# A change to a kernel

A Trainium2 kernel in raw Bass. Each change is traced through the code before it is run; then its result is given, and at the end why.

## The inputs

From the reference program:

~~~python
kernel_name = 'mk_seq_postln_d1_jaxref_r8_ae1b4d'
_drawn_inputs = setup_inputs
def setup_inputs(seed: int=0):
    np.random.seed(seed)
    _w = jnp.asarray
    def _L0_attn_setup():
        import jax, jax.numpy as jnp
        import numpy as np
        D_MODEL = 256
        H = 16
        D_K = D_MODEL // H
        key = jax.random.key(seed)
        ks = jax.random.split(key, 9)
        b, n, d = (2, 256, D_MODEL)
        s = 1.0 / np.sqrt(d)
        return {'x': jax.random.normal(ks[0], (b, n, d), jnp.float32), 'Wq': jax.random.normal(ks[1], (d, d), jnp.float32) * s, 'bq': jax.random.normal(ks[2], (d,), jnp.float32) * 0.01, 'Wk': jax.random.normal(ks[3], (d, d), jnp.float32) * s, 'bk': jax.random.normal(ks[4], (d,), jnp.float32) * 0.01, 'Wv': jax.random.normal(ks[5], (d, d), jnp.float32) * s, 'bv': jax.random.normal(ks[6], (d,), jnp.float32) * 0.01, 'Wo': jax.random.normal(ks[7], (d, d), jnp.float32) * s, 'bo': jax.random.normal(ks[8], (d,), jnp.float32) * 0.01}
    _L0_attn_in = _L0_attn_setup()
    def _L0_ffn_setup():
        import jax, jax.numpy as jnp
        import numpy as np
        B, S, H = (1, 128, 256)
        F = 128
        E = 16
        K = 2
        NS = 1
        ROUTE_SCALE = 1.0
        key = jax.random.key(seed)
        ks = jax.random.split(key, 8)
        def w(k, shape, fan_in):
            return jax.random.normal(k, shape, jnp.float32) * fan_in ** (-0.5)
        return {'hidden_states': jax.random.normal(ks[0], (B, S, H), jnp.float32), 'gate_w': w(ks[1], (H, E), H), 'expert_bias': jnp.zeros((E,), jnp.float32), 'shared_gate_w': w(ks[2], (H, F * NS), H), 'shared_up_w': w(ks[3], (H, F * NS), H), 'shared_down_w': w(ks[4], (F * NS, H), F * NS), 'experts_gate_up': w(ks[5], (E, H, 2 * F), H), 'experts_down': w(ks[6], (E, F, H), F)}
    _L0_ffn_in = _L0_ffn_setup()
    _d = {'L0_attn_x': _L0_attn_in['x'], 'L0_attn_Wq': _L0_attn_in['Wq'], 'L0_attn_bq': _L0_attn_in['bq'], 'L0_attn_Wk': _L0_attn_in['Wk'], 'L0_attn_bk': _L0_attn_in['bk'], 'L0_attn_Wv': _L0_attn_in['Wv'], 'L0_attn_bv': _L0_attn_in['bv'], 'L0_attn_Wo': _L0_attn_in['Wo'], 'L0_attn_bo': _L0_attn_in['bo'], 'L0_ffn_gate_w': _L0_ffn_in['gate_w'], 'L0_ffn_expert_bias': _L0_ffn_in['expert_bias'], 'L0_ffn_shared_gate_w': _L0_ffn_in['shared_gate_w'], 'L0_ffn_shared_up_w': _L0_ffn_in['shared_up_w'], 'L0_ffn_shared_down_w': _L0_ffn_in['shared_down_w'], 'L0_ffn_experts_gate_up': _L0_ffn_in['experts_gate_up'], 'L0_ffn_experts_down': _L0_ffn_in['experts_down']}
    _x0 = _d['L0_attn_x']
    _d['L0_attn_x'] = jax.random.normal(jax.random.fold_in(jax.random.key(seed), 1), (4, 1024, 256), dtype=_x0.dtype)
    del _x0
    return _d
def setup_inputs(seed=0):
    import zlib
    import numpy as np
    out = dict(_drawn_inputs(seed))
    spreads = {'L0_ffn_expert_bias': (0.0, 0.1)}
    factors = {'L0_attn_bq': 8.0, 'L0_attn_bk': 8.0}
    for name, (base, spread) in spreads.items():
        noise = np.random.default_rng([zlib.crc32(name.encode()), seed]).standard_normal(out[name].shape)
        drawn = base * np.exp(spread * noise) if base else spread * noise
        out[name] = jnp.asarray(drawn.astype(out[name].dtype))
    for name, factor in factors.items():
        out[name] = (out[name] * factor).astype(out[name].dtype)
    return out
~~~

## The kernel

This version passes the check below. Parts that the changes do not touch are left out, as marked.

~~~python
from contextlib import ExitStack
import numpy as np
import concourse.bass as bass
from concourse import mybir
F32 = mybir.dt.float32
BF16 = mybir.dt.bfloat16
I32 = mybir.dt.int32
U32 = mybir.dt.uint32
ALU = mybir.AluOpType
ACT = mybir.ActivationFunctionType
AX = mybir.AxisListType
CONSTANTS = 6
P = 128
B, N, D = 4, 1024, 256
H, DK = 16, 16
DC = D // P
GH = 4
GROUPS = H // GH
GW = GH * DK
STEPS = B * GROUPS
CH = 512
HALVES = N // CH
CT = CH // P
NT = N // P
TILES = B * NT
E, F, TOPK = 16, 128, 2
# ... lines 27 to 43 left out
STACKS = 3
# ... lines 45 to 54 left out
    order, n, done, spent = [], 0, 0, 0
# ... lines 56 to 82 left out
def ring_before(item, first, last, second=False):
    at = RING_USERS.index(item) - len(RING)
    while at >= 0:
        if present(RING_USERS[at], first, last):
            return RING_USERS[at], 0
        at -= len(RING)
    if first:
# ... lines 90 to 102 left out
    per = len(EARLY) / (6 * EARLY_CHUNKS)
    return list(range(round(slot * per), round((slot + 1) * per)))
SECTIONS = 2
CHUNKS = B * HALVES
SEC_CHUNKS = CHUNKS // SECTIONS
SEC_TILES = TILES // SECTIONS
SEC_BLOCKS = SEC_TILES * TOPK + E
SEC_PAIRS = SEC_BLOCKS // 2
SEC_ROWS = SEC_BLOCKS * P
PAIRS = SECTIONS * SEC_PAIRS
FILLS = 4
ROW = D + 4
# ... lines 115 to 121 stand in the diff
    eng.wait_ge(sem, value)
def wait_apart(eng, sem, value, waited):
    eng.wait_ge(sem, value)
    eng.sem_inc(waited, 1)
def staggered(eng, stages, count, base=0, turns=None, until=None, beside=None):
    lag = max(b for b, _ in stages)
    def turn(t, k2, r):
        for behind, stage in stages:
            if isinstance(t, int) and not base <= t - behind < base + count:
                continue
            stage(t - behind, k2 + (r - behind) // 2, (r - behind) % 2)
    low, high = turns or (base, base + count + lag)
    start = max(base + lag + 2, low)
    start += start % 2
    end = min(base + count, high, until or high) // 2 * 2
    if start >= end:
        start = end = high
    for t in range(low, start):
        turn(t, t // 2, t % 2)
    if start < end:
        with eng.Fori(start // 2, end // 2) as j:
            turn(2 * j, j, 0)
            turn(2 * j + 1, j, 1)
    for t in range(end, high):
        turn(t, t // 2, t % 2)
        if beside is not None:
            beside(t)
def build(nc, x, xT, Wq, bq, Wk, bk, Wv, bv, Wo, bo, gate_w, expert_bias, sg_w, su_w, sd_w, gu_w, down_w, out):
    with ExitStack() as ctx:
        def sb(name, shape, dt):
            return ctx.enter_context(nc.sbuf_tensor(name, shape, dt))
        def sem(name):
            return ctx.enter_context(nc.semaphore(name))
        def dram(name, shape, dt):
            return nc.dram_tensor(name, shape, dt, kind="Internal").ap()
        qk_parts = dram("qk_parts", (2, 3, B * D, N), BF16)
        y_sorted = [dram(f"y_sorted{g}", (SEC_ROWS, ROW), F32) for g in range(SECTIONS)]
        z_back = dram("z_back", (TRASH + TRASHES * P, D), F32)
        ps = ctx.enter_context(nc.psum_tensor("ps", [P, 8, CH], F32))
        wqk = sb("wqk", [P, 2, DC, D], F32)
        wv = sb("wv", [P, DC, D], F32)
        wo = sb("wo", [P, DC, D], F32)
        bqk = sb("bqk", [P, 2, DC], F32)
        bv_all = sb("bv_all", [P, D], F32)
        bo_all = sb("bo_all", [P, D], F32)
        gate = sb("gate", [P, DC, E], F32)
        ebias = sb("ebias", [P, E], F32)
        wsg = sb("wsg", [P, DC, F], F32)
        wsu = sb("wsu", [P, DC, F], F32)
        wsd = sb("wsd", [P, D], F32)
        wgu = sb("wgu", [P, E, DC, 2 * F], F32)
        wdn = sb("wdn", [P, E, D], F32)
        ident = sb("ident", [P, P], F32)
        ident_b = sb("ident_b", [P, P], BF16)
        mask_b = sb("mask_b", [P, P], BF16)
        before_b = sb("before_b", [P, P], BF16)
        ones_b = sb("ones_b", [P, P], BF16)
        iota_e = sb("iota_e", [P, E], F32)
        iota_blk = sb("iota_blk", [P, SEC_BLOCKS], F32)
        minus_half = sb("minus_half", [P, CT], F32)
        v_home = sb("v_home", [P, TILES * ROW], F32)
        v_all = v_home[:, 0:STEPS * NT * GW].rearrange("p (a b c) -> p a b c", b=NT, c=GW)
        y_rows_all = v_home[:, :].rearrange("p (t d) -> p t d", d=ROW)
        y_all = y_rows_all[:, :, 0:D]
        y_ids = y_rows_all[:, :, D:ROW].bitcast(I32)
        a_all = sb("a_all", [P, STEPS, NT, GW], F32)
        sh_all = a_all[:, :, :, :].rearrange("p a b c -> p (a b c)").rearrange("p (t d) -> p t d", d=D)
        stacks = sb("stacks", [P, 2, 2, GH, N], BF16)
        yT_all = stacks[:, :, :, :, :].rearrange("p a b c d -> p (a b c d)").bitcast(F32) \
            .rearrange("p (c t) -> p c t", c=DC)
        work = sb("work", [P, 7168 + TRASHES * ROW], F32)
        def piece(at, *dims):
            n = int(np.prod(dims))
            v = work[:, at:at + n]
            if len(dims) == 2:
                v = v.rearrange("p (a b) -> p a b", b=dims[1])
            if len(dims) == 3:
                v = v.rearrange("p (a b c) -> p a b c", b=dims[1], c=dims[2])
            return v
# ... lines 201 to 208 left out
        third = wgu[:, :, :, :].rearrange("p e c n -> p (e c n)")[:, 0:2 * GH * N // 2].bitcast(BF16) \
            .rearrange("p (s h t) -> p s h t", s=2, h=GH)
        qs = [stacks[:, 0, 0], stacks[:, 1, 0], third[:, 0]]
        ks = [stacks[:, 0, 1], stacks[:, 1, 1], third[:, 1]]
        ones_ready = sem("ones_ready")
        vg_ready = sem("vg_ready")
        stack_loaded = [sem(f"stack_loaded{r}") for r in range(STACKS)]
        def load_stacks(sp, i, r):
            for n, (qp, kp) in enumerate(PRODUCTS):
                for s, (dst, part) in enumerate(((qs, qp), (ks, kp))):
                    sp.dma_start(dst[r][n * DK:(n + 1) * DK],
                                 qk_parts[s, part, bass.ds(i * GW, GW), :]
# ... lines 221 to 265 left out
        def copy_maxima(dve, i, qc, bank):
            dve.wait_ge(mT_ready[qc], i + 1)
            wait_count(dve, m_loaded[qc], 48 * i)
            dve.tensor_copy(mT[qc][:, :], ps[0:3 * GH, bank, :].bitcast(BF16)[:, 0:CH]).then_inc(mT_copied[qc], 1)
# ... lines 270 to 288 left out
        def load_max(sp, i, r, qc):
            sp.wait_ge(mT_copied[qc], i + 1)
            for part in range(3):
                sp.dma_start(qs[r][KS + part:KS + part + 1, :, qc * CH:(qc + 1) * CH],
                             mT[qc][part * GH:(part + 1) * GH, :]).then_inc(m_loaded[qc], 16)
        with ExitStack() as c1:
# ... lines 295 to 310 left out
            def _(sp):
                def load(c, b, half):
                    wait_count(sp, v_ready[1], c - 1)
                    sp.dma_start(xt[half], xT_v[:, :, bass.ds(c * CH, CH)]).then_inc(xt_loaded[half], 16)
                def store(c, b, half):
                    for t in range(4):
                        sp.wait_ge(lo_ready, c * 4 + t + 1)
                        sp.dma_start(
                            qk_parts[t // 2, :, bass.ds(b * D + (t % 2) * P, P), half * CH:(half + 1) * CH]
                            .rearrange("r p t -> p r t"), parts[t]).then_inc(stored[t], 16)
# ... lines 321 to 331 left out
            def _(pool):
# ... lines 333 to 337 left out
                pool.memset(minus_half[:, :], -0.5).then_inc(const_zeroed, 1)
# ... lines 339 to 353 left out
                def low(c, b, half):
# ... lines 355 to 363 left out
            def _(act):
                for i, (w, bias) in enumerate(((Wq, bq), (Wk, bk))):
                    act.dma_start(wqk[:, i], w.rearrange("(c p) n -> p c n", p=P)).then_inc(wqk_loaded[i], 16)
                    act.dma_start(bqk[:, i], bias).then_inc(bqk_loaded, 16)
# ... lines 368 to 378 left out
                def high(c, t):
                    act.wait_ge(proj_ready[t], c + 1)
                    wait_count(act, stored[t], 16 * c)
                    act.activation(parts[t][:, 0, :], ps[:, t, :], ACT.Identity,
                                   bias=bqk[:, t // 2, t % 2:t % 2 + 1]).then_inc(hi_ready, 1)
                def middle(c, t):
                    act.wait_ge(rest_ready[t], c + 1)
                    act.activation(parts[t][:, 1, :], rest[t], ACT.Copy).then_inc(mid_ready, 1)
# ... lines 387 to 430 left out
            def _(pe):
# ... lines 432 to 444 left out
                def project(c, b, half):
# ... lines 446 to 456 left out
                    for i in range(2):
# ... lines 458 to 460 left out
                        for j in range(2):
                            tt = 2 * i + j
                            for h in range(DC):
                                mm = pe.matmul(ps[:, 4 + i, j * D:(j + 1) * D],
# ... lines 465 to 467 left out
                        if isinstance(c, int):
                            early(c, 4 + i)
                staggered(pe, [(0, project)], CHUNKS, until=CHUNKS - 4)
        with ExitStack() as c2:
            probs = piece(0, PSLOTS * GH, CH)
            blank = piece(7168, TRASHES, ROW)
            SCORE_BANK, OUT_BANK = 0, 6
            blank_ready = sem("blank_ready")
            blank_stored = sem("blank_stored")
            score_ready = sem("score_ready")
            exp_done = sem("exp_done")
# ... lines 479 to 486 left out
            def _(sp):
                def step(i, r, more=True, load=True):
                    load_max(sp, i, r, 1)
                    if more:
                        if load:
                            wait_count(sp, pv_done, NU * i)
                            load_stacks(sp, i + 2, (r + 2) % STACKS)
                        load_max(sp, i + 1, (r + 1) % STACKS, 0)
                step(0, 0)
                sp.wait_ge(blank_ready, 2)
                with sp.Fori(0, FILLS) as j:
                    for q in range(STACKS):
                        step(STACKS * j + q + 1, (q + 1) % STACKS)
                        if q < SECTIONS:
                            part = SEC_ROWS // FILLS
                            for a in range(part // (P * TRASHES)):
                                sp.dma_start(y_sorted[q][bass.ds(j * part + a * P * TRASHES, P * TRASHES), :]
                                             .rearrange("(b p) d -> p b d", p=P), blank)\
                                    .then_inc(blank_stored, 16)
                step(13, 13 % STACKS)
                step(14, 14 % STACKS, load=False)
                step(15, 15 % STACKS, more=False)
                sp.wait_ge(blank_stored, 16 * SECTIONS * SEC_ROWS // (P * TRASHES))
            @blk.gpsimd
            def _(pool):
                pool.memset(vg[2][:, :, :, DK:32], 1.0).then_inc(ones_ready, 1)
                pool.memset(blank, 0.0).then_inc(blank_ready, 1)
                pool.wait_ge(blank_ready, 1)
                pool.iota(blank[:, :, D:ROW].bitcast(I32), [[P, TRASHES], [0, ROW - D]], base=TRASH,
                          channel_multiplier=1).then_inc(blank_ready, 1)
                def mask(i, u):
                    off = P * (UNITS[u][1] - CT * UNITS[u][0])
                    s = (u % PSLOTS) * GH
                    wait_apart(pool, exp_done, 2 * (NU * i + u) + 2, pool_waited)
                    blk_ = probs[:, s:s + GH, off:off + P]
                    pool.affine_select(out=blk_, in_=blk_, compare_op=ALU.is_ge, fill=0.0, base=0,
                                       pattern=[[0, GH], [1, P]], channel_multiplier=-1).then_inc(masked, 1)
                def step(i, r, more=True):
                    for u in DIAG[:CT]:
                        mask(i, u)
                    if more:
                        wait_count(pool, pv_done, NU * (i - 1))
                        values(pool, i + 1, (r + 1) % STACKS)
                    for u in DIAG[CT:]:
                        mask(i, u)
                for i in range(STACKS + 1):
                    step(i, i % STACKS)
                with pool.Fori(1, 4) as j:
                    for q in range(STACKS):
                        step(STACKS * j + q + 1, (q + 1) % STACKS)
                step(13, 13 % STACKS)
# ... lines 538 to 540 left out
            def _(act):
                def exp(i, u):
# ... lines 543 to 545 left out
                    for pair in range(2):
                        act.wait_ge(score_ready, 2 * (NU * i + u) + pair + 1)
                        act.activation(probs[:, s + 2 * pair:s + 2 * pair + 2, off:CH],
                                       ps[:, SCORE_BANK + 2 * pair:SCORE_BANK + 2 * pair + 2, off:CH],
                                       ACT.Exp, scale=float(DK) ** -0.5).then_inc(exp_done, 1)
                def copy_out(i, qc):
                    act.wait_ge(pv_done, NU * i + (CT if qc == 0 else NU))
                    wait_count(act, oT_ready, 2 * i + qc - 1)
                    act.activation(oT[qc][:, :], ps[:, OUT_BANK, :], ACT.Copy).then_inc(o_copied, 1)
                def step(i, prev=True):
                    for u in range(NU):
                        exp(i, u)
                        if u == 0 and prev:
                            copy_out(i - 1, 1)
                        if u == CT:
                            copy_out(i, 0)
# ... lines 562 to 567 left out
            def _(dve):
# ... lines 569 to 578 left out
                def step(i, first=False, last=False):
                    max_parts(dve, i, 1)
                    for item in ORDER:
                        what, n, _ = item
                        if item not in RING_USERS or not present(item, first, last):
                            continue
                        if what == "max":
                            piece_maximum(dve, i + 1, n, ring_bank(item))
                            if n == NM0 - 1:
                                max_parts(dve, i + 1, 0)
                        elif what == "turn_max":
                            copy_maxima(dve, i + 1 - n, n, ring_bank(item))
                        else:
                            normalise(i - n, n)
# ... lines 593 to 598 left out
            def _(pe):
# ... lines 600 to 640 left out
                def step(i, k3, r, first=False, last=False, second=False):
                    pe.wait_ge(vg_ready, i + 1)
                    for item in ORDER:
                        what, n, pair = item
                        if item == ("max", 0, 0) and not last:
                            pe.wait_ge(stack_loaded[(r + 1) % STACKS], 192 * (k3 + (r + 1) // STACKS) + 192)
                        if what == "scores":
                            scores(i, r, n, pair)
                        elif what == "weigh":
                            if n >= 0:
                                weigh(i, r, n)
                            elif not first:
                                weigh(i - 1, (r - 1) % STACKS, NU - 1)
                        elif present(item, first, last):
                            ring_free(i, item, first, last, second)
                            if what == "max":
                                piece_scores(pe, i + 1, (r + 1) % STACKS, n, ring_bank(item))
                            elif what == "turn_max":
                                turn_maxima(pe, i + 1 - n, n, ring_bank(item))
                            else:
                                turn_out(i - n, n)
# ... lines 662 to 671 stand in the diff
                turn_out(STEPS - 1, 1)
        held.close()
        scores_all = sb("scores_all", [P, TILES, E], F32)
        chosen = sb("chosen", [P, TOPK, TILES], F32)
        weight = sb("weight", [P, TOPK, TILES], F32)
        row_of = sb("row_of", [P, TOPK, TILES], U32)
        block_expert = sb("block_expert", [P, SECTIONS * SEC_BLOCKS], U32)
        with ExitStack() as c3:
            def small(name, shape, dt=F32):
                return c3.enter_context(nc.sbuf_tensor(name, shape, dt))
            attn = [piece(1024 * r, CT, D) for r in range(2)]
            attnT = [piece(2048 + 1024 * r, DC, CH) for r in range(2)]
            xr = [piece(4096 + 1024 * r, CT, D) for r in range(2)]
            res = [piece(6144 + 1024 * r, CT, D) for r in range(2)]
            yT = [small(f"yT{r}", [P, DC, CH]) for r in range(2)]
            stats = small("stats", [P, CT, 6])
            moments = [small(f"moments{r}", [P, CT, 2]) for r in range(2)]
            rstd = [small(f"rstd{r}", [P, CT]) for r in range(2)]
            enl = small("enl", [P, CT, E])
            biased = small("biased", [P, CT, E])
            top = small("top", [P, CT, 8])
            top_at = small("top_at", [P, CT, 8], U32)
            gact = [wqk[:, r, :, :].rearrange("p c n -> p (c n)") for r in range(2)]
            TE = SEC_TILES * E
# ... lines 696 to 698 left out
            pick = [by_tile(picks_at[:, TE * j:TE * (j + 1)]) for j in range(TOPK)]
            at = 2 * TE
            sorting = small("sorting", [P, at + SEC_BLOCKS + (2 * TOPK + 1) * SEC_TILES])
            run = [by_tile(sorting[:, TE * j:TE * (j + 1)]) for j in range(2)]
            over = piece(4096, SEC_BLOCKS, E)
            before_blk = sorting[:, at:at + SEC_BLOCKS]
            at += SEC_BLOCKS
            row_f, top_s = [sorting[:, at + k * TOPK * SEC_TILES:at + (k + 1) * TOPK * SEC_TILES]
                            .rearrange("p (j t) -> p j t", j=TOPK) for k in range(2)]
            at += 2 * TOPK * SEC_TILES
            sum_s = sorting[:, at:at + SEC_TILES]
            cnt = [bv_all[:, E * j:E * (j + 1)] for j in range(8)]
            cnt_i = [bv_all[:, E * (8 + j):E * (9 + j)].bitcast(I32) for j in range(2)]
            pick_b = small("pick_b", [P, SEC_TILES, E], BF16)
            ys = [piece(2 * ROW * r, 2, ROW) for r in range(2)]
            ysT = [piece(1040 + 512 * r, DC, 2, P) for r in range(2)]
# ... lines 715 to 728 stand in the diff
            attn_ready = sem("attn_ready")
            aT_ready = sem("aT_ready")
            aT_copied = sem("aT_copied")
# ... lines 732 to 751 left out
            scattered = [[[sem(f"scattered{g}_{j}_{q}") for q in range(2)] for j in range(TOPK)]
                         for g in range(SECTIONS)]
            ids_written = sem("ids_written")
            home_ready = sem("home_ready")
            gate_ready = sem("gate_ready")
            up_ready = sem("up_ready")
            gact_ready = sem("gact_ready")
            hid_ready = sem("hid_ready")
# ... lines 760 to 766 stand in the diff
            gx_ready = sem("gx_ready")
            hx_ready = sem("hx_ready")
            hxT_ready = sem("hxT_ready")
# ... lines 770 to 772 left out
            gathered = [sem(f"gathered{r}") for r in range(ZSLOTS)]
            first_added = sem("first_added")
            both_added = sem("both_added")
            stats2_ready = sem("stats2_ready")
# ... lines 777 to 782 stand in the diff
            o_v = out.rearrange("b (t p) d -> p (b t) d", p=P)
# ... lines 784 to 790 stand in the diff
                low, high = [4 * (s - LAST_FROM) // 3 for s in (t, t + 1)]
                return [u for u in range(low, high) if 0 <= u < tiles]
            blk = c3.enter_context(nc.Block())
            @blk.sync
            def _(sp):
                def load_x(c, b, r):
                    wait_count(sp, res_ready, c - 1)
                    sp.dma_start(xr[r], x_v[:, bass.ds(c * CT, CT), :]).then_inc(x_loaded[r], 16)
                staggered(sp, [(0, load_x)], CHUNKS, turns=(0, 2))
                sp.dma_start(wgu[:, :, :, :].rearrange("p e c n -> p (e c) n"),
                             gu_w.rearrange("e (c p) n -> p (e c) n", p=P)).then_inc(wgu_loaded, 16)
                staggered(sp, [(0, load_x)], CHUNKS, turns=(2, CHUNKS))
                def load_z(u):
                    wait_count(sp, both_added, u - ZSLOTS + 1)
# ... lines 805 to 822 stand in the diff
                        wait_count(sp, home_ready, n - 1)
                        sp.dma_start(ys[r], y_rows[g][:, bass.ds(2 * n - g * SEC_BLOCKS, 2), :])\
                            .then_inc(ys_loaded[r], 16)
                    for j in range(TOPK):
                        for q in range(2):
# ... lines 828 to 834 stand in the diff
                for c in range(CHUNKS):
                    sp.wait_ge(out_stored[c], 16)
            @blk.gpsimd
            def _(pool):
                def add_bias(c, b, r):
                    pool.wait_ge(x_loaded[r], 16 * b + 16)
                    pool.tensor_tensor(xr[r], xr[r], bo_all[:, :].unsqueeze(1).broadcast_to((P, CT, D)),
                                       ALU.add).then_inc(xb_ready, 1)
                def deviation(c, b, r):
# ... lines 844 to 846 left out
                    pool.tensor_tensor(rstd[r][:, :], rstd[r][:, :], minus_half[:, :], ALU.pow)\
                        .then_inc(rstd_ready, 1)
# ... lines 849 to 902 stand in the diff
                    wait_count(act, aT_ready, c - 1)
                    act.activation(attn[r].rearrange("p t (g e) -> p t g e", g=GROUPS),
                                   a_all[:, bass.ds(b * GROUPS, GROUPS), r * CT:(r + 1) * CT, :]
                                   .rearrange("p g t e -> p t g e"), ACT.Copy).then_inc(attn_ready, 1)
                def copy_attn(c, b, r):
                    act.wait_ge(aT_ready, c + 1)
                    wait_count(act, wo_ready, 2 * c - 2)
                    act.activation(attnT[r], ps[:, 0:2, :], ACT.Copy).then_inc(aT_copied, 1)
                def save_y(c, b, r):
                    act.wait_ge(y_ready, c + 1)
                    act.activation(y_all[:, bass.ds(c * CT, CT), :], res[r], ACT.Copy).then_inc(y_saved, 1)
                def copy_y(c, b, r):
                    act.wait_ge(yT_ready, c + 1)
                    wait_count(act, logit_ready, c - 1)
                    act.activation(yT[r][:, :, :], ps[:, 4:6, :], ACT.Copy).then_inc(yT_copied, 1)
                    act.wait_ge(yT_copied, c + 1)
                    act.activation(yT_all[:, :, bass.ds(c * CH, CH)], yT[r][:, :, :], ACT.Copy).then_inc(yT_saved, 1)
                def exp(c, b, r):
                    act.wait_ge(logit_ready, c + 1)
                    wait_count(act, route_step, RS * (c - 1) + 1)
                    act.activation(enl[:, :, :], ps[:, 6, 0:CT * E].rearrange("p (t e) -> p t e", e=E), ACT.Exp,
                                   scale=-1.0).then_inc(enl_ready, 1)
# ... lines 925 to 928 left out
                def turned(n, k2, r):
                    act.wait_ge(ysT_ready, n + 1)
                    wait_count(act, gu_ready, n - 1)
                    act.activation(ysT[r].rearrange("p h k t -> p (h k t)"), ps[:, r, :], ACT.Copy)\
                        .then_inc(ysT_copied, 1)
                def silu(n, k2, r):
                    act.wait_ge(gu_ready, n + 1)
                    wait_count(act, hx_ready, n - 1)
                    act.activation(gx[r], ps[:, 2 + r, :].rearrange("p (k c) -> p k c", k=2)[:, :, 0:F], ACT.Silu)\
# ... lines 938 to 945 stand in the diff
                              turns=(low, high))
                chunk_turns(0, CHUNKS + 1)
# ... lines 948 to 950 left out
                gate(1, 0, 1)
                exp(CHUNKS - 2, B - 1, 0)
# ... lines 953 to 962 stand in the diff
                    wait_count(dve, yT_ready, c - 1)
                    wait_count(dve, y_saved, c - 1)
                    dve.wait_ge(xb_ready, c + 1)
                    for i in range(2):
                        dve.wait_ge(wo_ready, 2 * c + i + 1)
                        ins = dve.tensor_tensor(res[r][:, 2 * i:2 * i + 2, :],
                                                ps[:, 2 + i, :].rearrange("p (t d) -> p t d", d=D),
# ... lines 970 to 977 left out
                def norm(c, b, r):
                    dve.wait_ge(rstd_ready, c + 1)
                    for t in range(CT):
                        ins = dve.tensor_scalar(res[r][:, t, :], res[r][:, t, :],
                                                moments[r][:, t, 0:1], rstd[r][:, t:t + 1], ALU.subtract, ALU.mult)
                    ins.then_inc(y_ready, 1)
                def route(c, b, r):
                    tiles = bass.ds(c * CT, CT)
# ... lines 986 to 1009 left out
                def pick_experts(g):
                    dve.wait_ge(route_step, RS * SEC_CHUNKS * (g + 1))
# ... lines 1012 to 1051 left out
                def rows(g, up_to, first):
# ... lines 1053 to 1057 left out
                    link(dve.tensor_tensor(base, base, first.unsqueeze(1).broadcast_to((P, SEC_TILES, E)), ALU.add))
                    for j in range(TOPK):
                        link(dve.tensor_tensor(prod, pick[j], base, ALU.mult))
                        link(dve.tensor_reduce(row_f[:, j, :], prod, AX.X, ALU.add))
                    dve.tensor_copy(row_of[:, :, tiles_of(g)], row_f).then_inc(rows_ready, 1)
                def block_experts(g, ends):
                    link(dve.tensor_tensor(over, iota_blk[:, :].unsqueeze(2).broadcast_to((P, SEC_BLOCKS, E)),
                                           ends.unsqueeze(1).broadcast_to((P, SEC_BLOCKS, E)), ALU.is_ge))
                    link(dve.tensor_reduce(before_blk, over, AX.X, ALU.add))
                    link(dve.tensor_scalar(before_blk, before_blk, float(E - 1), None, ALU.min))
                    dve.tensor_copy(block_expert[:, g * SEC_BLOCKS:(g + 1) * SEC_BLOCKS], before_blk)\
                        .then_inc(blocks_ready, 1)
                def shared_hidden(c):
                    dve.wait_ge(gact_ready, c + 1)
                    dve.wait_ge(up_ready, c + 1)
                    dve.tensor_tensor(gact[c % 2], gact[c % 2], ps[:, 4 * (c % 2) + 1, :], ALU.mult)\
                        .then_inc(hid_ready, 1)
                def shared_add(c):
                    for i in range(2):
                        dve.wait_ge(down_ready, 2 * c + i + 1)
                        dve.wait_ge(y_saved, c + 1)
                        tiles = slice(c * CT + 2 * i, c * CT + 2 * i + 2)
# ... lines 1080 to 1085 stand in the diff
                    dve.tensor_tensor(hx[r], gx[r], ps[:, 2 + r, :].rearrange("p (k c) -> p k c", k=2)[:, :, F:2 * F],
                                      ALU.mult).then_inc(hx_ready, 1)
                def hidden_turned(n, k2, r):
                    dve.wait_ge(hxT_ready, n + 1)
                    wait_count(dve, z_ready, n - 1)
                    dve.tensor_copy(hxT[r], ps[:, 4 + r, 0:2 * P].rearrange("p (k t) -> p k t", k=2))\
# ... lines 1092 to 1101 stand in the diff
                    dve.scalar_tensor_tensor(a[:, t, :], z[:, 1, :], weight[:, 1, u:u + 1], a[:, t, :],
                                             ALU.mult, ALU.add).then_inc(both_added, 1)
# ... lines 1104 to 1115 stand in the diff
                        ins.then_inc(out_ready, 1)
                def last_stage(t):
                    for u in last_tiles(t, SEC_TILES + NORM_BEHIND):
                        if u < SEC_TILES:
                            combine(u)
                        if u >= NORM_BEHIND:
                            second_norm(u - NORM_BEHIND)
                def chunk_turns(low, high):
                    staggered(dve, [(1, norm), (0, residual), (3, route)], CHUNKS, turns=(low, high))
# ... lines 1125 to 1149 left out
                shared_add(5)
                weights(1)
                shared_hidden(7)
# ... lines 1153 to 1166 stand in the diff
                    pe.wait_ge(attn_ready, c + 1)
                    wait_count(pe, aT_copied, c)
                    for h in range(DC):
# ... lines 1170 to 1173 left out
                def project(c, b, r):
                    pe.wait_ge(aT_copied, c + 1)
                    wait_count(pe, res_ready, c)
                    for i in range(2):
                        for t in (2 * i, 2 * i + 1):
                            for h in range(DC):
                                mm = pe.matmul(ps[:, 2 + i, (t % 2) * D:(t % 2 + 1) * D],
# ... lines 1181 to 1227 left out
                def turn_rows(n, k2, r):
                    pe.wait_ge(ys_loaded[r], 16 * k2 + 16)
# ... lines 1230 to 1285 left out
                pe.wait_ge(blocks_ready, SECTIONS)
# ... lines 1287 to 1290 left out
def kernel(**inputs):
# ... lines 1292 to 1305 left out
    for name in _INS:
        a = _np.ascontiguousarray(given[name])
        arrays[f"in_{name}"] = a
        args.append(nc.dram_tensor(f"in_{name}", a.shape, _mybir.dt.from_np(a.dtype), kind="ExternalInput").ap())
    args.append(nc.dram_tensor("out_0", (B, N, D), _mybir.dt.float32, kind="ExternalOutput").ap())
# ... lines 1311 to 1313 left out
~~~

## The check

Each version is built for the chip and then run in the instruction-level simulator with its race detector on. The run must end, and the outputs must be finite and agree with the reference within bounds. A version can fail by a data race, a semaphore race, a deadlock, NaN or inf, wrong values, a read of memory that it has not written, or a refusal by the build. The simulator fills memory that was never written with NaN and refuses most reads of bytes that still belong to an earlier tile. The race detector takes semaphore waits and drains, with what follows from them, as order. Queue order serves between TensorE's matmuls and transposes, except in the row-tile case below; on another engine it does not order a compute instruction's write after an earlier compute instruction's read, whatever the distance. It also counts as data races, when nothing orders them, two engines on one PSUM bank and 32-partition quadrant, reads included; two matmuls from different row tiles of one tiling mode into one bank and quadrant; and two Pool instructions in which different Q7 cores both read or both write the same 16 partitions, the cores being counted from each operand's start partition. A wait on an engine's compute instruction covers its earlier compute instructions. Most reads of SBUF or PSUM bytes last written under another tensor's name are refused, padding included.

## Change 1, to the kernel above

~~~diff
--- before.py
+++ after.py
@@ -115,7 +115,7 @@
 TRASH = TOPK * TILES * P
 TRASHES = 4
 ZSLOTS = 5
-IDS = 6
+ZS = 4
 def wait_count(eng, sem, value):
     if isinstance(value, int) and value <= 0:
         return
@@ -662,10 +662,8 @@
                 step(0, 0, 0, first=True)
                 step(1, 0, 1, second=True)
                 pe.wait_ge(ones_ready, 2 * STACKS)
-                with pe.Fori(0, 4) as j:
-                    for q in range(STACKS):
-                        step(STACKS * j + q + 2, j + (q + 2) // STACKS, (q + 2) % STACKS)
-                step(14, 4, 14 % STACKS)
+                for i in range(2, STEPS - 1):
+                    step(i, i // STACKS, i % STACKS)
                 step(15, 5, 15 % STACKS, last=True)
                 weigh(STEPS - 1, 15 % STACKS, NU - 1)
                 pe.wait_ge(a_written, 2 * STEPS - 1)
@@ -715,14 +713,16 @@
             gx = [piece(2064 + 256 * r, 2, F) for r in range(2)]
             hx = [piece(2576 + 256 * r, 2, F) for r in range(2)]
             hxT = [piece(3088 + 256 * r, 2, P) for r in range(2)]
-            zs = [piece(3600 + 512 * r, 2, D) for r in range(2)]
-            home = small("home", [P, IDS, 2], U32)
-            zg = [piece(4624 + 512 * r, TOPK, D) for r in range(ZSLOTS)]
-            acc = [yT[r][:, :, :].rearrange("p c t -> p (c t)").rearrange("p (t d) -> p t d", d=D) for r in range(2)]
-            acc.append(piece(7184, CT, D))
+            zs = [piece(3600 + 512 * r, 2, D) for r in range(ZS)]
+            home = small("home", [P, 2 * PAIRS], U32)
+            zg = [piece(5648 + 512 * r, TOPK, D) for r in range(ZSLOTS)]
+            acc_all = stacks[:, :, :, :, :].rearrange("p a b c d -> p (a b c d)").bitcast(F32) \
+                .rearrange("p (t d) -> p t d", d=D)
+            acc = [acc_all[:, c * CT:(c + 1) * CT, :] for c in range(CHUNKS)]
             moments2 = [small(f"second_moments{r}", [P, CT, 2]) for r in range(2)]
             stats2 = small("second_stats", [P, CT, 6])
             rstd2 = [small(f"second_rstd{r}", [P, CT]) for r in range(2)]
+            shift2 = [small(f"second_shift{r}", [P, CT]) for r in range(2)]
             wgu_loaded = sem("wgu_loaded")
             x_loaded = [sem(f"x_loaded{r}") for r in range(2)]
             xb_ready = sem("xb_ready")
@@ -760,7 +760,7 @@
             down_ready = sem("down_ready")
             shared_done = sem("shared_done")
             ys_loaded = [sem(f"ys_loaded{r}") for r in range(2)]
-            z_stored = [sem(f"z_stored{r}") for r in range(2)]
+            z_stored = [sem(f"z_stored{r}") for r in range(ZS)]
             ysT_ready = sem("ysT_ready")
             ysT_copied = sem("ysT_copied")
             gu_ready = sem("gu_ready")
@@ -777,6 +777,8 @@
             moments2_ready = sem("moments2_ready")
             rstd2_step = sem("rstd2_step")
             rstd2_ready = sem("rstd2_ready")
+            normed = sem("normed")
+            shift_step = sem("shift_step")
             out_ready = sem("out_ready")
             out_stored = [sem(f"out_stored{c}") for c in range(CHUNKS)]
             x_v = x.rearrange("b (t p) d -> p (b t) d", p=P)
@@ -784,7 +786,8 @@
             RS = 4 + 2 * CT
             y_rows = [y_sorted[g].rearrange("(n p) d -> p n d", p=P) for g in range(SECTIONS)]
             z_tiles = z_back[0:TRASH, :].rearrange("(j t p) d -> p t j d", j=TOPK, p=P)
-            LAST_FROM = SEC_PAIRS + 6
+            LAST_FROM = SEC_PAIRS + 7
+            SENT_BEFORE = 12
             COUNT_BANK = 7
             NORM_BEHIND = CT + 3
             def last_tiles(t, tiles=SEC_TILES):
@@ -805,18 +808,17 @@
                     sp.dma_start(zg[u % ZSLOTS], z_tiles[:, u]).then_inc(gathered[u % ZSLOTS], 16)
                 def store(c):
                     sp.wait_ge(out_ready, c + 1)
-                    sp.dma_start(o_v[:, c * CT:(c + 1) * CT, :], acc[c % len(acc)]).then_inc(out_stored[c], 16)
+                    sp.dma_start(o_v[:, c * CT:(c + 1) * CT, :], acc[c]).then_inc(out_stored[c], 16)
                 def z_complete(g):
-                    for r in range(2):
-                        sp.wait_ge(z_stored[r], 32 * (g + 1) * SEC_PAIRS // 2)
+                    for r in range(ZS):
+                        sp.wait_ge(z_stored[r], 32 * (g + 1) * SEC_PAIRS // ZS)
                 def beside_rows(n):
                     if n == LAST_FROM:
                         z_complete(0)
                     for u in last_tiles(n):
                         load_z(u)
-                    c, left = divmod(n - (LAST_FROM + 10), 3)
-                    if 0 <= c < SEC_CHUNKS and left == 0:
-                        store(c)
+                    if n == PAIRS - 1:
+                        store(0)
                 for g in range(SECTIONS):
                     def load_rows(n, k2, r):
                         wait_count(sp, ysT_ready, n - 1)
@@ -828,7 +830,8 @@
                             sp.wait_ge(scattered[g][j][q], 16 * SEC_TILES // 2)
                     staggered(sp, [(0, load_rows)], SEC_PAIRS, base=g * SEC_PAIRS,
                               until=LAST_FROM if g else None, beside=beside_rows if g else None)
-                store(SEC_CHUNKS - 1)
+                for c in range(1, SEC_CHUNKS):
+                    store(c)
                 z_complete(1)
                 for u in range(SEC_TILES, TILES):
                     load_z(u)
@@ -849,54 +852,57 @@
                 def write_ids(j, low, high):
                     pool.iota(y_ids[:, low:high, :], [[P, high - low], [0, ROW - D]], base=(j * TILES + low) * P,
                               channel_multiplier=1).then_inc(ids_written, 1)
-                def scatter(g, j, q):
-                    low = g * SEC_TILES + q * SEC_TILES // 2
-                    high = low + SEC_TILES // 2
-                    if j == 1:
+                def scatter(g, i):
+                    j, t = divmod(i, SEC_TILES)
+                    q, first = divmod(t, SEC_TILES // 2)
+                    t += g * SEC_TILES
+                    if j == 1 and first == 0:
                         pool.wait_ge(scattered[g][0][q], 16 * SEC_TILES // 2)
-                        write_ids(1, low, high)
+                        write_ids(1, t, t + SEC_TILES // 2)
                         pool.wait_ge(ids_written, 2 * g + q + 2)
-                    for t in range(low, high):
-                        pool.indirect_dma_start(
-                            out=y_sorted[g], out_offset=bass.IndirectOffsetOnAxis(ap=row_of[:, j, t:t + 1], axis=0),
-                            in_=y_rows_all[:, t, :], in_offset=None).then_inc(scattered[g][j][q], 16)
-                def take_home(n):
-                    wait_count(pool, z_stored[n % 2], 32 * ((n - IDS) // 2 + 1))
-                    pool.wait_ge(ys_loaded[n % 2], 16 * (n // 2) + 16)
-                    pool.tensor_copy(home[:, n % IDS, :], ys[n % 2][:, :, D].bitcast(U32)).then_inc(home_ready, 1)
+                    pool.indirect_dma_start(
+                        out=y_sorted[g], out_offset=bass.IndirectOffsetOnAxis(ap=row_of[:, j, t:t + 1], axis=0),
+                        in_=y_rows_all[:, t, :], in_offset=None).then_inc(scattered[g][j][q], 16)
                 def send_home(n):
                     pool.wait_ge(home_ready, n + 1)
                     pool.wait_ge(z_copied, n + 1)
                     for k in range(2):
                         pool.indirect_dma_start(
-                            out=z_back, out_offset=bass.IndirectOffsetOnAxis(ap=home[:, n % IDS, k:k + 1], axis=0),
-                            in_=zs[n % 2][:, k, :], in_offset=None).then_inc(z_stored[n % 2], 16)
-                def second_deviation(c):
+                            out=z_back, out_offset=bass.IndirectOffsetOnAxis(ap=home[:, 2 * n + k:2 * n + k + 1], axis=0),
+                            in_=zs[n % ZS][:, k, :], in_offset=None).then_inc(z_stored[n % ZS], 16)
+                def second_deviation(c, shifted=False):
                     r = c % 2
                     pool.wait_ge(moments2_ready, CT * c + CT)
+                    if c >= SEC_CHUNKS + 2:
+                        pool.wait_ge(normed, CT * (c - 1 - SEC_CHUNKS))
                     pool.tensor_scalar(rstd2[r][:, :], moments2[r][:, :, 1], EPS, None, ALU.add)\
                         .then_inc(rstd2_step, 1)
                     pool.wait_ge(rstd2_step, c + 1)
-                    pool.tensor_tensor(rstd2[r][:, :], rstd2[r][:, :], minus_half[:, :], ALU.pow)\
-                        .then_inc(rstd2_ready, 1)
+                    last = pool.tensor_tensor(rstd2[r][:, :], rstd2[r][:, :], minus_half[:, :], ALU.pow)
+                    if shifted:
+                        last.then_inc(shift_step, 1)
+                        pool.tensor_scalar(shift2[r][:, :], moments2[r][:, :, 0], -1.0, None, ALU.mult)\
+                            .then_inc(shift_step, 1)
+                        pool.wait_ge(shift_step, 2 * (c + 1 - SEC_CHUNKS))
+                        last = pool.tensor_tensor(shift2[r][:, :], shift2[r][:, :], rstd2[r][:, :], ALU.mult)
+                    last.then_inc(rstd2_ready, 1)
                 write_ids(0, 0, TILES)
                 staggered(pool, [(0, add_bias), (1, deviation)], CHUNKS)
                 pool.wait_ge(ids_written, 1)
+                SCATTERS = TOPK * SEC_TILES
                 for g in range(SECTIONS):
                     pool.wait_ge(rows_ready, g + 1)
-                    for j in range(TOPK):
-                        for q in range(2):
-                            scatter(g, j, q)
-                for t in range(PAIRS + 3):
-                    if t < PAIRS:
-                        take_home(t)
-                    c, left = divmod(t - (LAST_FROM + 5), 3)
+                    for i in range(SCATTERS if g == 0 else SENT_BEFORE):
+                        scatter(g, i)
+                for n in range(PAIRS):
+                    send_home(n)
+                    if n < SCATTERS - SENT_BEFORE:
+                        scatter(1, SENT_BEFORE + n)
+                    c, left = divmod(n - (LAST_FROM + 2), 3)
                     if 0 <= c < SEC_CHUNKS and left == 0:
                         second_deviation(c)
-                    if t >= 3:
-                        send_home(t - 3)
                 for c in range(SEC_CHUNKS, CHUNKS):
-                    second_deviation(c)
+                    second_deviation(c, shifted=True)
             @blk.scalar
             def _(act):
                 def gather_heads(c, b, r):
@@ -938,8 +944,8 @@
                         .then_inc(gx_ready, 1)
                 def result(n, k2, r):
                     act.wait_ge(z_ready, n + 1)
-                    wait_count(act, z_stored[r], 32 * k2)
-                    act.activation(zs[r], ps[:, 6 + r, :].rearrange("p (k d) -> p k d", k=2), ACT.Copy)\
+                    wait_count(act, z_stored[n % ZS], 32 * (n // ZS))
+                    act.activation(zs[n % ZS], ps[:, 6 + r, :].rearrange("p (k d) -> p k d", k=2), ACT.Copy)\
                         .then_inc(z_copied, 1)
                 def chunk_turns(low, high):
                     staggered(act, [(0, gather_heads), (0, copy_attn), (2, save_y), (2, copy_y), (3, exp)], CHUNKS,
@@ -953,10 +959,15 @@
                 exp(CHUNKS - 1, B - 1, 1)
                 staggered(act, [(0, gate)], CHUNKS, turns=(2, CHUNKS))
                 act.wait_ge(wgu_loaded, 16)
-                staggered(act, [(0, turned), (1, silu), (3, result)], PAIRS)
+                staggered(act, [(0, turned), (1, silu), (3, result)], PAIRS, until=2)
                 for c in range(SEC_CHUNKS, CHUNKS):
-                    act.wait_ge(out_ready, c + 1)
-                    act.dma_start(o_v[:, c * CT:(c + 1) * CT, :], acc[c % len(acc)]).then_inc(out_stored[c], 16)
+                    act.wait_ge(rstd2_ready, c + 1)
+                    for t in range(CT):
+                        act.activation(acc[c][:, t, :], acc[c][:, t, :], ACT.Identity,
+                                       scale=rstd2[c % 2][:, t:t + 1], bias=shift2[c % 2][:, t:t + 1])\
+                            .then_inc(normed, 1)
+                    act.wait_ge(normed, CT * (c + 1 - SEC_CHUNKS))
+                    act.dma_start(o_v[:, c * CT:(c + 1) * CT, :], acc[c]).then_inc(out_stored[c], 16)
             @blk.vector
             def _(dve):
                 def residual(c, b, r):
@@ -1080,6 +1091,9 @@
                         dve.tensor_tensor(sh_all[:, tiles, :], y_all[:, tiles, :],
                                           ps[:, 2 + i, :].rearrange("p (t d) -> p t d", d=D),
                                           ALU.add).then_inc(shared_done, 1)
+                def take_home(n, k2, r):
+                    dve.wait_ge(ys_loaded[r], 16 * k2 + 16)
+                    dve.tensor_copy(home[:, bass.ds(2 * n, 2)], ys[r][:, :, D].bitcast(U32)).then_inc(home_ready, 1)
                 def hidden(n, k2, r):
                     dve.wait_ge(gx_ready, n + 1)
                     wait_count(dve, hxT_ready, n - 1)
@@ -1092,10 +1106,8 @@
                         .then_inc(hxT_copied, 1)
                 def combine(u):
                     c, t = u // CT, u % CT
-                    z, a = zg[u % ZSLOTS], acc[c % len(acc)]
+                    z, a = zg[u % ZSLOTS], acc[c]
                     dve.wait_ge(gathered[u % ZSLOTS], 16 * (u // ZSLOTS + 1))
-                    if t == 0 and c >= len(acc):
-                        dve.wait_ge(out_stored[c - len(acc)], 16)
                     dve.scalar_tensor_tensor(a[:, t, :], z[:, 0, :], weight[:, 0, u:u + 1], sh_all[:, u, :],
                                              ALU.mult, ALU.add).then_inc(first_added, 1)
                     dve.wait_ge(first_added, u + 1)
@@ -1104,12 +1116,14 @@
                     dve.wait_ge(both_added, u + 1)
                     dve.bn_stats(stats2[:, t, :], a[:, t, :]).then_inc(stats2_ready, 1)
                     dve.wait_ge(stats2_ready, u + 1)
+                    if t == 0:
+                        wait_count(dve, rstd2_ready, c - 1)
                     dve.bn_aggr(moments2[c % 2][:, t, :], stats2[:, t, :]).then_inc(moments2_ready, 1)
                 def second_norm(u):
                     c, t = u // CT, u % CT
                     if t == 0:
                         dve.wait_ge(rstd2_ready, c + 1)
-                    a = acc[c % len(acc)][:, t, :]
+                    a = acc[c][:, t, :]
                     ins = dve.tensor_scalar(a, a, moments2[c % 2][:, t, 0:1],
                                             rstd2[c % 2][:, t:t + 1], ALU.subtract, ALU.mult)
                     if t == CT - 1:
@@ -1153,14 +1167,10 @@
                 shared_add(6)
                 block_experts(1, ends)
                 shared_add(7)
-                staggered(dve, [(0, hidden), (1, hidden_turned)], PAIRS, until=LAST_FROM // 2 * 2, beside=last_stage)
+                staggered(dve, [(0, take_home), (1, hidden), (2, hidden_turned)], PAIRS, until=LAST_FROM // 2 * 2,
+                          beside=last_stage)
                 for u in range(SEC_TILES, TILES):
                     combine(u)
-                    if u % CT == 1 and u > SEC_TILES + CT:
-                        for v in range(u - 1 - CT, u - 1):
-                            second_norm(v)
-                for v in range(TILES - CT, TILES):
-                    second_norm(v)
             @blk.tensor
             def _(pe):
                 def turn_attn(c, b, r):
~~~

### Trace

1. The hunks, in order.
   - `IDS` goes; `ZS = 4` arrives.
   - The PE attention `Fori` becomes a Python range from 2 to 14.
   - `zs` has 4 slots, `home` is `[P, 2*PAIRS]`, `zg` moves to 5648, `acc` moves into `stacks`, and `shift2` is new.
   - `z_stored` has 4 semaphores; `normed` and `shift_step` are new.
   - `LAST_FROM` becomes 31 and `SENT_BEFORE` is 12.
   - SP: `store`, `z_complete` and `beside_rows` change.
   - Pool: `scatter` is called one tile at a time, `take_home` leaves, `send_home` uses `n % ZS`, and `second_deviation` may also produce a shift.
   - ACT: `result` uses 4 slots, the loop is unrolled, and chunks 4 to 7 are normalised there.
   - DVE: `take_home` arrives, the stages shift by one, and the late `second_norm` calls go.

2. Constants: SEC_TILES = 16, SEC_BLOCKS = 48, SEC_PAIRS = 24, PAIRS = 48, ROW = 260. PE unroll: the old i = 3j+q+2 carried k3 = j+(q+2)//3 = i//3 and slot i%3. The new calls give the same for 2..14.

3. Space in `work` (7168+1040 = 8208 floats). `zs` ends at 3600+4*512 = 5648. `zg` ends at 5648+5*512 = 8208. Both fit exactly. `over` spans 4096..4864 and overlaps `zs[0..2]`; the PE waits `blocks_ready >= SECTIONS`, and `result` waits `z_ready`, so DVE is finished with `over`. `home` grows by 336 bytes per partition.

4. Does `acc` in `stacks` overwrite `yT_all` while it is still needed? 32 tiles × 256 floats fill the 8192 floats of `stacks`. DVE runs `shared_hidden(7)` with `wait_ge(up_ready, 8)` and `wait_ge(gact_ready, 8)` before any `combine`, so the PE's shared gate and up reads are done. Both views have one tensor name. Closed.

5. `take_home` on DVE: `ys_loaded[r] >= 16*k2+16`, then columns 2n, 2n+1 of `home`. n = 0 writes 0,1; n = 20 writes 40,41; n = 47 writes 94,95. No column is reused, so the removed `z_stored` wait protected nothing that remains. The SP reload of `ys` waits `home_ready >= n-1`, that is `take_home(n-2)`. Ids stay below 2^24, so even an fp32 path on VectorE would keep them exact.

6. DVE turns: lag 2, start 4, end 30, then turns 30..49 unrolled. `last_tiles` gives u = 0 at 31, 2,3 at 33, 6,7 at 36, 22 at 48. All 23 are covered. Does `second_norm(0)` at turn 36 deadlock? It needs `rstd2_ready >= 1`, which Pool gives after `send_home(33)`. That needs `result(33)` at ACT turn 36, hence `turned(36)` and `silu(35)`. DVE has issued `take_home(36)`, `hidden(35)` and `hidden_turned(34)` before the beside call. The PE stage lags are left out; a lag of 3 for the down product needs nothing later from DVE. No cycle shows.

7. Scatters of section 1: i = 0..11 go first, then 12..31 beside n = 0..19. At i = 16 the wait is `scattered[1][0][0] >= 128`, at i = 24 `scattered[1][0][1] >= 128`; both groups of eight were issued before. `ids_written` waits are 4 and 5, which match. SP needs section 1 only after load 23, while Pool at n = 19 needs only rows up to about 22. No deadlock.

8. `z_stored` counts: 32 per n on semaphore n%4, so section 0 gives 192 each, and `z_complete(0)` waits 32*24//4 = 192. Send 24 can add nothing before 192, because `result(24)` waits `z_stored[0] >= 192`. The second gives 384. With `until=2`, `start` is 6 and `end` is 2, so ACT's n are all integers and `n % ZS` is legal.

9. The second norm. `bn_aggr` of chunk 2 into `moments2[0]` waits `rstd2_ready >= 1` for Pool's reads. DVE's own read in `second_norm(0)` precedes `stats2_ready`, waited for at u = 8. Pool at c = 6 waits `normed >= 4`, so ACT is finished with `rstd2[0]` and `shift2[0]`. At c = 4 it waits `moments2_ready >= 20`, which covers DVE's norm of chunk 2. `shift_step` waits 2, 4, 6, 8 match two increments per call. ACT computes x*rstd - mean*rstd and waits `normed` before its DMA. Closed.

10. The destinations of `send_home`. `pool.iota(blank[:, :, D:ROW]..., [[P, TRASHES], ...], base=TRASH, channel_multiplier=1)` gives padding rows the id TRASH + 128*b + p with b = 0..3. The fill pieces are 4 blocks long, from multiples of 1536 rows, so block m has padding id TRASH + 128*(m%4) + p. Pair n holds blocks 2n and 2n+1: n even uses b = 0,1 and n odd b = 2,3. Pairs n and n+2 therefore write the same `z_back` rows wherever both blocks have padding at partition p.

11. What ordered them before? `result(n)` waited `z_stored[n%2] >= 32*(n//2)`, that is both DMAs of `send_home(n-2)`, then raised `z_copied`, for which `send_home(n)` waits. Four trash blocks matched two pairs in flight. Now `wait_count(act, z_stored[n % ZS], 32 * (n // ZS))` covers only n-4. For n = 22 the wait is `z_stored[2] >= 160`, which is send 18. ACT's earlier waits in `result(21)` and `result(20)` cover sends 17 and 16. `home_ready >= 23` says nothing about sends. Scatter waits ended at i = 24 and concern `scattered`.

12. Does queue order help? The Trainium skill's DMA page states that DMAs on one queue or engine are not ordered in their writes, only by the completion semaphore. So send 20 and send 22 are unordered.

13. Does the data collide? A section has 4096 chosen rows in 48 blocks. With 16 experts rounded up, about 40 blocks are used, so blocks around 40..47 are entirely padding. Blocks 40,41 (n = 20) and 44,45 (n = 22) then name the same 256 trash rows. Expert tails four blocks apart collide too, near partition 127. If the detector took the whole `z_back` as the destination, the two back-to-back k sends of the passing kernel would already collide, so the rows named must be what counts, unless scattered writes go unchecked.

14. Weighing. Trash values are never gathered, so the output stays right. Waits, space and counts close elsewhere. What remains is a write-write overlap in DRAM between sends two pairs apart, opened by going from two to four slots with `TRASHES` still 4. A data race is the forecast; the doubt is how the detector treats indirect writes.

Verdict before the run: it fails with a data race (chance of passing: 27 in 100).

### Result

The version failed with a data race.

~~~text
RaceCondition: Single-core race (core 0)
WRITE(z_back) without proper synchronization with prior op WRITE(z_back) that updates z_stored3 to 80, but this WRITE only waited on z_stored3 >= 64. Both are SDMA packets (numbered per (queue, engine) ring, over the whole run, in the order their producers registered them): prior is packet #77 on SWDGE queue 0 (qPoolDynamic) engine 8; current is packet #83 on SWDGE queue 0 (qPoolDynamic) engine 8: same ring (engine 8), but no packet from #77 up to (not including) #83 carries DMB or WB, and a bit on the later packet itself orders nothing before it. Remedy: DMB or WB on the earlier packet (or on [cut]
Prior Instruction I-7331 :  PL DMACopy out=[dt.float32@z_back_set:[[256, 8704], [1, 256]]] in=[dt.float32@work_set+5136:[[8208, 128], [1, 256]], dt.uint32@home_set+22:[[96, 128], [1, 1]], R[Pool_last_index_7329]] queue=qPoolDynamic mode=Copy oob_is_err=True cce_op=AluOpType.bypass single_packet=False ant_dge_precooked=False  update:S[z_stored3]+=16
Current Instruction I-7356 :  PL DMACopy out=[dt.float32@z_back_set:[[256, 8704], [1, 256]]] in=[dt.float32@work_set+4112:[[8208, 128], [1, 256]], dt.uint32@home_set+26:[[96, 128], [1, 1]], R[Pool_last_index_7354]] queue=qPoolDynamic mode=Copy oob_is_err=True cce_op=AluOpType.bypass single_packet=False ant_dge_precooked=False  update:S[z_stored1]+=16
~~~

## Trying a fix

Step 11 found this fault. Columns `home_set+22` and `home_set+26` are sends 11 and 13. The prior's `z_stored3` value 80 is 64 plus send 11's first 16; the current one is covered only to 64, through send 7. Its trash rows repeat.

~~~diff
--- before.py
+++ after.py
@@ -867,4 +867,5 @@
                     pool.wait_ge(home_ready, n + 1)
                     pool.wait_ge(z_copied, n + 1)
+                    wait_count(pool, z_stored[(n - 2) % ZS], 32 * ((n - 2) // ZS + 1))
                     for k in range(2):
                         pool.indirect_dma_start(
~~~

Send 13 now waits `z_stored[3] >= 96`, both DMAs of send 11, so equal trash rows are ordered; neighbouring sends use different ones. For n = 0 and 1 the count is 0 and is skipped. Four `zs` slots stay. Each count needs only sends already issued, and the next increment there is send n+2, later on Pool, so no new deadlock or semaphore race. The late section, which this failure hid, carries the remaining doubt. Chance of passing: 83 in 100.

The patched version passed the check.

The run confirms that ordering send n after send n-2 closes the race; no second fault showed, and the patched version was not run on a chip. It cures the fault and keeps four `zs` slots for ACT's copies, but gives up scatters of more than two pairs in flight, even where they share no rows. Eight trash blocks would keep four pairs on separate rows, but they need more room and a rewritten fill: eight does not divide the 12 blocks of a fill, and `FILLS` is also the trip count of SP's `Fori`, so it cannot be changed alone.

## Why change 1 failed

The deciding rule, from the message and the Trainium skill's DMA page, is that one ring does not by itself order two writes. The page names the completion semaphore as the order that a kernel author has; the message would also take a DMB or WB bit on the earlier packet, which these packets lack. Before the change, `wait_count(act, z_stored[r], 32 * k2)` in `result(n)` gave that order, as it covered send n-2. The writes are truly unordered on a chip, but `z_tiles` reads only `z_back[0:TRASH]`, so the code shows no output harmed there (not run).

The trace in hindsight. Steps 10 to 12 decided it, and they hold. The result settles step 13's doubt: the detector does follow the rows that an indirect write names. Step 13's main example, pairs 20 and 22, rested on a guess of about 40 used blocks; the reported sends are in section 0, likely the case it added of expert tails four blocks apart. The trace named no second fault, and the patched version's pass shows none. Steps 3, 4 and 6 leaned on PE lines left out.

To carry over. When a change deepens the slots of scattered stores, compare the new number of stores in flight with every rotation of shared destination rows, dummy rows for padding included, and check that a wait covers the last user of the same rows.
